# A change to a kernel

A Trainium2 kernel in Tile for eight cores. Each change is traced through the code before it is run; then its result is given, and at the end why.

## The inputs

From the reference program:

~~~python
kernel_name = 'mk_adaln_ffn_d2_seqx_r4_14c0d7'
~~~

The reference program's inputs, by name, type and shape, before any split over the cores:

~~~text
x: bfloat16 [8, 256, 256]
cond_8: bfloat16 [8, 8]
L0_cond_W_base: bfloat16 [256, 256]
L0_cond_b_base: bfloat16 [256]
L0_cond_As: bfloat16 [8, 16, 256]
L0_cond_Bs: bfloat16 [8, 256, 16]
L0_ffn_ln_g: bfloat16 [256]
L0_ffn_ln_b: bfloat16 [256]
L0_ffn_aw1: bfloat16 [256, 1024]
L0_ffn_ab1: bfloat16 [1024]
L0_ffn_aw2: bfloat16 [1024, 256]
L0_ffn_ab2: bfloat16 [256]
L0_ffn_gate_w: bfloat16 [256, 6]
L0_ffn_gate_b: bfloat16 [6]
L0_ffn_ew1: bfloat16 [6, 256, 512]
L0_ffn_eb1: bfloat16 [6, 512]
L0_ffn_ew2: bfloat16 [6, 512, 256]
L0_ffn_eb2: bfloat16 [6, 256]
L0_ffn_gens: bfloat16 [4, 256, 256]
L0_ffn_gc_w: bfloat16 [512, 1]
L0_ffn_gc_b: bfloat16 [1]
L1_cond_weight: bfloat16 [8, 256, 256]
L1_cond_mask: bfloat16 [256, 256]
L1_cond_bias: bfloat16 [256]
L1_ffn_router_w: bfloat16 [256, 14]
L1_ffn_rms_w: bfloat16 [14, 256]
L1_ffn_w1: bfloat16 [14, 256, 512]
L1_ffn_w2: bfloat16 [14, 512, 256]
L1_ffn_rms_w_s: bfloat16 [2, 256]
L1_ffn_w1_s: bfloat16 [2, 256, 512]
L1_ffn_w2_s: bfloat16 [2, 512, 256]
~~~

## The kernel

This version passes the check below. Parts that the changes do not touch are left out, as marked.

~~~python
import concourse.bass as bass
import concourse.tile as tile
from concourse import mybir
from concourse.masks import make_identity
from concourse.kernels.custom_comms.mesh import tile_mesh_allgather_device
F32 = mybir.dt.float32
BF = mybir.dt.bfloat16
AF = mybir.ActivationFunctionType
OP = mybir.AluOpType
GROUPS = [list(range(8))]
SQUARINGS = 5
def input_shard_spec():
    return {
        "x": (("core_a", "core_b", "hbm"), None, None),
        "cond_8": (("core_a", "core_b", "hbm"), None),
        "L0_ffn_gens": (("core_a", "core_b"), None, None),
    }
def kernel(tc, ins, outs):
    nc = tc.nc
    out = outs[0]
    ins = {k: v[:] for k, v in ins.items()}
    from contextlib import ExitStack
    with ExitStack() as ctx:
        cst = ctx.enter_context(tc.sbuf_pool(name="cst", bufs=1))
        wrk = ctx.enter_context(tc.sbuf_pool(name="wrk", bufs=2))
        psH = ctx.enter_context(tc.psum_pool(name="psH", bufs=5))
        psO = ctx.enter_context(tc.psum_pool(name="psO", bufs=3))
        psM = psO
        def ct(shape, dt, name):
            return cst.tile(shape, dt, name=name, tag=name)
        ident = ct([128, 128], BF, "ident")
# ... lines 32 to 34 left out
        vp = nc.vector.partition_id()
        vch = vp % 2
        vtr = (vp // 2 + 1) % 2
# ... lines 38 to 44 left out
        wb_sb = ct([128, 2, 256], BF, "wb_sb")
# ... lines 46 to 51 left out
        rowb = ct([128, 1280], BF, "rowb")
# ... lines 53 to 55 left out
        eb2p = ct([128, 256], BF, "eb2p")
        nc.vector.memset(eb2p[:], 0.0)
        sel0 = ct([128, 128], BF, "sel0")
# ... lines 59 to 68 left out
        gw = ct([128, 2, 6], BF, "gw")
# ... lines 70 to 80 left out
        lw = ct([128, 8, 2, 256], BF, "lw")
        msk = ct([128, 2, 256], BF, "msk")
# ... lines 83 to 100 left out
        DEPTH = 4
        hist = []
        for dst, src in big:
            i_ = nc.sync.dma_start(out=dst, in_=src)
            if len(hist) >= DEPTH:
                tc.add_manual_dep(i_.ins, hist[-DEPTH].ins.name, mybir.DependencyInfo(mybir.DependencyClass.Sync, mybir.DependencyReason.DATA), reason="pace")
# ... lines 107 to 116 left out
        nc.gpsimd.dma_start(out=rw[:], in_=ins["L1_ffn_router_w"].rearrange("(c p) e -> p c e", p=128))
        def mm(o, l, r, s, e):
            nc.tensor.matmul(o, lhsT=l, rhs=r, start=s, stop=e)
        def tps(dst, src):
            nc.tensor.transpose(dst, src, ident[:])
        def copy_v(dst, src):
            nc.vector.tensor_copy(dst, src)
        def copy_s(dst, src):
            nc.scalar.copy(dst, src)
        def transpose256(src, name):
            ps = psM.tile([128, 2, 256], BF, name=name, tag="o")
            for c in range(2):
                for m in range(2):
                    tps(ps[:, c, m * 128:(m + 1) * 128], src[:, m, c * 128:(c + 1) * 128])
            return ps
        sc = 2.0 ** -SQUARINGS
        def ew(name, tag=None, bufs=1):
            return cst.tile([128, 2, 2, 256], BF, name=name, tag=tag or name, bufs=bufs)
        def sst(o, a, s, b):
            nc.vector.scalar_tensor_tensor(out=o, in0=a, scalar=s, in1=b, op0=OP.mult, op1=OP.add)
        A = ew("A")
        A4 = ew("A4")
        iblk = ct([128, 2, 256], BF, "iblk")
        def expm_start():
            nc.vector.tensor_scalar(out=A[:, :, 0], in0=g_sb[:], scalar1=sc, scalar2=None, op0=OP.mult)
            ps = transpose256(g_sb, "ps_gT")
            nc.vector.tensor_scalar(out=A[:, :, 1], in0=ps[:], scalar1=sc, scalar2=None, op0=OP.mult)
            nc.vector.tensor_scalar(out=A4[:, :, 0, :], in0=A[:, :, 0, :], scalar1=4.0, scalar2=None, op0=OP.mult)
            nc.gpsimd.memset(iblk[:], 0.0)
            for m in range(2):
                nc.gpsimd.tensor_copy(iblk[:, m, m * 128:(m + 1) * 128], ident[:])
        def prod(X, Ys, name):
            p_ = [psH.tile([128, 256], F32, name=f"{name}{m}", tag="h") for m in range(2)]
            for m in range(2):
                for k in range(2):
                    for n, Y in enumerate(Ys):
                        mm(p_[m][:], X[:, k, 1, m * 128:(m + 1) * 128], Y[:, k, 0, :],
                           k == 0 and n == 0, k == 1 and n == len(Ys) - 1)
            return p_
        def twin(X, name):
            pt = psM.tile([128, 2, 256], BF, name=name, tag="o")
            for m in range(2):
                for c in range(2):
                    tps(pt[:, c, m * 128:(m + 1) * 128], X[:, m, 0, c * 128:(c + 1) * 128])
            for c in range(2):
                nc.scalar.copy(X[:, c, 1, :], pt[:, c, :])
        def expm():
            p_ = prod(A, [A], "ps_a2")
            a2 = ew("a2")
            for m in range(2):
                nc.vector.tensor_copy(a2[:, m, 0, :], p_[m][:])
            yield
            twin(a2, "ps_a2T")
            W = cst.tile([128, 2, 256], F32, name="W", tag="W")
            sst(W[:], a2[:, :, 0], 0.5, A[:, :, 0])
            yield
            p_ = prod(a2, [A4, a2], "ps_y")
            E = ew("E0", "xe", 2)
            for m in range(2):
                sst(E[:, m, 0, :], p_[m][:], 1.0 / 24, W[:, m, :])
            yield
            twin(E, "ps_ET")
            yield
            for s in range(SQUARINGS - 1):
                p_ = prod(E, [E], f"ps_s{s}")
                nE = ew(f"E{s + 1}", "xe", 2)
                for m in range(2):
                    sst(nE[:, m, 0, :], E[:, m, 0, :], 2.0, p_[m][:])
                yield
                twin(nE, f"ps_E{s}T")
                E = nE
                yield
            selL = ct([128, 2, 128], BF, "selL")
            selR = ct([128, 2, 256], BF, "selR")
            q_ = ct([128, 256], F32, "q_")
            nc.vector.tensor_copy(selL[:], E[:].rearrange("p k i (c f) -> p k (i c) f", f=128)[:, :, bass.ds((1 - vtr) * 2 + vch, 1), :].rearrange("p k a f -> p k (a f)"))
            nc.vector.tensor_copy(selR[:], E[:, :, bass.ds(vtr, 1), :].rearrange("p k a f -> p k (a f)"))
            sst(q_[:], E[:].rearrange("p k i f -> p (k i) f")[:, bass.ds(vch * 2 + vtr, 1), :].rearrange("p a f -> p (a f)"), 2.0,
                iblk[:, bass.ds(vch, 1), :].rearrange("p a f -> p (a f)"))
            yield
            pl_ = psH.tile([128, 256], F32, name="ps_last", tag="h")
            for k in range(2):
                mm(pl_[:], selL[:, k, :], selR[:, k, :], k == 0, k == 1)
            emine = ct([128, 256], BF, "emine")
            nc.vector.tensor_tensor(out=emine[:], in0=pl_[:], in1=q_[:], op=OP.add)
            tile_mesh_allgather_device(tc, eall[:], emine[:], "R p f -> S p R f", replica_groups=GROUPS)
            yield
        eall = ct([128, 8, 256], BF, "eall")
        xT = ct([128, 2, 256], BF, "xT")
        wbT = ct([128, 2, 256], BF, "wbT")
# ... lines 207 to 212 left out
        nhalf = ct([128, 1], F32, "nhalf")
        nc.vector.memset(nhalf[:], -0.5)
        def cond_ab():
            ps = psM.tile([128, 2, 128], BF, name="ps_as", tag="o")
            for c in range(2):
                tps(ps[:, c, :], as_sb[:, c * 128:(c + 1) * 128])
            copy_s(asT[:], ps[:])
            ps = psM.tile([128, 2, 128], BF, name="ps_bs", tag="o")
            for c in range(2):
                tps(ps[:, c, :], bs_sb[:, c].rearrange("p e r -> p (e r)"))
            nc.scalar.mul(wer2[:], wer[:], 2.0)
            copy_s(bsT[:], ps[:].rearrange("p a b -> p (a b)"))
        def cond_h():
            ps = psM.tile([128, 256], F32, name="ps_h", tag="o")
            for c in range(2):
                mm(ps[:], asT[:, c, :], xT[:, c, :], c == 0, c == 1)
            nc.scalar.mul(hT[:], ps[:], wer2[:])
        def small_a():
            ps = psM.tile([128, 128], BF, name="ps_rowsA", tag="o")
            tps(ps[:], rowsA[:])
            copy_v(cpk[:], ps[:, 0:16])
        st = [dict(), dict()]
        def l0_head(t):
            S = st[t]
            ts = slice(t * 128, (t + 1) * 128)
            py = psO.tile([128, 256], F32, name=f"py{t}", tag="o")
            for c in range(2):
                mm(py[:], xT[:, c, ts], wbT[:, c, :], c == 0, False)
            mm(py[:], hT[:, ts], bsT[:], False, False)
            mm(py[:], sel0[:], rowb[:, 0:256], False, True)
            yield
            bst = wrk.tile([128, 6], F32, name="bst", tag="bst")
            nc.vector.bn_stats(bst[:], py[:])
            mv = ct([128, 2], F32, f"mv{t}")
            nc.vector.bn_aggr(mv[:], bst[:])
            rstd = ct([128, 1], F32, f"rstd{t}")
            nc.vector.tensor_scalar(out=rstd[:], in0=mv[:, 1:2], scalar1=1e-5, scalar2=None, op0=OP.add)
            nc.gpsimd.tensor_tensor(out=rstd[:], in0=rstd[:], in1=nhalf[:], op=OP.pow)
            yield
            z = wrk.tile([128, 256], BF, name="z", tag="z")
            nc.vector.tensor_scalar(out=z[:], in0=py[:], scalar1=mv[:, 0:1], scalar2=rstd[:], op0=OP.subtract, op1=OP.mult)
            res = ct([128, 256], F32, f"res{t}")
            nc.vector.tensor_tensor(out=res[:], in0=py[:], in1=x_sb[:, t, :], op=OP.add)
            yield
            pz = psM.tile([128, 2, 128], BF, name=f"pz{t}", tag="o")
            xn = ct([128, 2, 128], BF, f"xn{t}")
            for c in range(2):
                tps(pz[:, c, :], z[:, c * 128:(c + 1) * 128])
            for c in range(2):
                nc.vector.tensor_scalar(out=xn[:, c, :], in0=pz[:, c, :], scalar1=cpk[:, c:c + 1], scalar2=cpk[:, 2 + c:3 + c], op0=OP.mult, op1=OP.add)
            S["xn"], S["res"], S["mv"], S["rstd"] = xn, res, mv, rstd
            yield
        vv = ct([128, 2, 12], BF, "vv")
        kk = ct([128, 3, 6], F32, "kk")
        def hilo(dst, src_f32, n):
            nc.vector.tensor_copy(dst[..., 0:n], src_f32)
            nc.vector.tensor_tensor(out=dst[..., n:2 * n], in0=src_f32, in1=dst[..., 0:n], op=OP.subtract)
        def router_consts():
            ggf = ct([128, 2, 6], F32, "ggf")
            for c in range(2):
                nc.vector.tensor_scalar(out=ggf[:, c, :], in0=gw[:, c, :], scalar1=cpk[:, c:c + 1], scalar2=None, op0=OP.mult)
            gg = ct([128, 2, 12], BF, "gg")
            hilo(gg, ggf[:], 6)
            bb = ct([128, 2, 3, 128], BF, "bb")
            for c in range(2):
                nc.gpsimd.tensor_copy(bb[:, c, 0, :], cpk[:, 12 + c:13 + c].to_broadcast([128, 128]))
                nc.gpsimd.memset(bb[:, c, 1, :], 1.0)
                nc.gpsimd.tensor_copy(bb[:, c, 2, :], cpk[:, 2 + c:3 + c].to_broadcast([128, 128]))
            yield
            ps = psM.tile([128, 12], F32, name="ps_u", tag="o")
            for c in range(2):
                mm(ps[:], bs_sb[:, c].rearrange("p e r -> p (e r)"), gg[:, c, :], c == 0, c == 1)
            uf = ct([128, 6], F32, "uf")
            copy_v(uf[:], ps[:, 0:6])
            nc.vector.tensor_tensor(out=uf[:], in0=uf[:], in1=ps[:, 6:12], op=OP.add)
            nc.vector.tensor_scalar(out=uf[:], in0=uf[:], scalar1=wer2[:], scalar2=None, op0=OP.mult)
            uu = ct([128, 12], BF, "uu")
            hilo(uu, uf[:], 6)
            yield
            vf = ct([128, 2, 6], F32, "vf")
            ps = psM.tile([128, 2, 12], F32, name="ps_v", tag="o")
            for k in range(2):
                for c in range(2):
                    mm(ps[:, k, :], wb_sb[:, c, k * 128:(k + 1) * 128], gg[:, c, :], c == 0, False)
                mm(ps[:, k, :], as_sb[:, k * 128:(k + 1) * 128], uu[:], False, True)
            copy_v(vf[:], ps[:, :, 0:6])
            nc.vector.tensor_tensor(out=vf[:], in0=vf[:], in1=ps[:, :, 6:12], op=OP.add)
            hilo(vv, vf[:], 6)
            yield
            ps = psM.tile([128, 3, 12], F32, name="ps_k", tag="o")
            for j in range(2):
                for c in range(2):
                    mm(ps[:, j, :], bb[:, c, j, :], gg[:, c, :], c == 0, c == 1)
            for c in range(2):
                mm(ps[:, 2, 0:6], bb[:, c, 2, :], gw[:, c, :], c == 0, False)
            mm(ps[:, 2, 0:6], sel0[:], rowb[:, 1024:1030], False, True)
            copy_v(kk[:], ps[:, :, 0:6])
            nc.vector.tensor_tensor(out=kk[:, 0:2, :], in0=kk[:, 0:2, :], in1=ps[:, 0:2, 6:12], op=OP.add)
            yield
        def l0_router(t):
            S = st[t]
            ts = slice(t * 128, (t + 1) * 128)
            mv, rstd = S["mv"], S["rstd"]
            pl = psM.tile([128, 12], F32, name=f"pl{t}", tag="o")
            for c in range(2):
                mm(pl[:], xT[:, c, ts], vv[:, c, :], c == 0, c == 1)
            lg = ct([128, 8], F32, f"lg{t}")
            nc.vector.memset(lg[:, 6:8], -1e30)
            tmp = wrk.tile([128, 6], F32, name="ltmp", tag="ltmp")
            nc.vector.tensor_tensor(out=tmp[:], in0=pl[:, 0:6], in1=kk[:, 0, :], op=OP.add)
            nc.vector.tensor_tensor(out=tmp[:], in0=tmp[:], in1=pl[:, 6:12], op=OP.add)
            tm2 = wrk.tile([128, 6], F32, name="ltm2", tag="ltm2")
            nc.vector.tensor_scalar(out=tm2[:], in0=kk[:, 1, :], scalar1=mv[:, 0:1], scalar2=None, op0=OP.mult)
            nc.vector.tensor_tensor(out=tmp[:], in0=tmp[:], in1=tm2[:], op=OP.subtract)
            nc.vector.scalar_tensor_tensor(out=lg[:, 0:6], in0=tmp[:], scalar=rstd[:], in1=kk[:, 2, :], op0=OP.mult, op1=OP.add)
            m8 = wrk.tile([128, 8], F32, name="m8", tag="m8")
            nc.vector.max(m8[:], lg[:])
            d = wrk.tile([128, 1], F32, name="d", tag="d")
            nc.vector.tensor_tensor(out=d[:], in0=m8[:, 0:1], in1=m8[:, 1:2], op=OP.subtract)
            th = wrk.tile([128, 1], F32, name="th", tag="th")
            nc.scalar.activation(th[:], d[:], AF.Tanh, scale=0.5)
            yield
            w2_ = wrk.tile([128, 1], F32, name="w2_", tag="w2_")
            nc.vector.tensor_scalar(out=w2_[:], in0=th[:], scalar1=-0.5, scalar2=0.5, op0=OP.mult, op1=OP.add)
            ge2 = wrk.tile([128, 6], F32, name="ge2", tag="ge2")
            nc.vector.tensor_scalar(out=ge2[:], in0=lg[:, 0:6], scalar1=m8[:, 1:2], scalar2=w2_[:], op0=OP.is_ge, op1=OP.mult)
            ge1 = wrk.tile([128, 6], F32, name="ge1", tag="ge1")
            nc.vector.tensor_scalar(out=ge1[:], in0=lg[:, 0:6], scalar1=m8[:, 0:1], scalar2=th[:], op0=OP.is_ge, op1=OP.mult)
            wf = ct([128, 6], F32, f"wf{t}")
            nc.vector.tensor_tensor(out=wf[:], in0=ge1[:], in1=ge2[:], op=OP.add)
            wp = ct([128, 128], BF, f"wp{t}")
            nc.gpsimd.memset(wp[:], 0.0)
            copy_v(wp[:, 0:6], wf[:])
            yield
            pwT = psM.tile([128, 128], BF, name=f"pwT{t}", tag="o")
            tps(pwT[:], wp[:])
            wT = ct([128, 128], BF, f"wT{t}")
            copy_v(wT[:], pwT[:])
            S["wf"], S["wT"] = wf, wT
            yield
        def gelu_chunks(hh, p_, cols, j0, n):
            for j in range(n):
                nc.scalar.activation(hh[:, j0 + j, :], p_[:, j, :], AF.Gelu, bias=cols[:, j:j + 1])
        def l0_ffn(t):
            S = st[t]
            xn = S["xn"]
            ah = wrk.tile([128, 8, 128], BF, name="ah", tag="ah")
            acc = ct([128, 256], F32, f"macc{t}")
            nb = ct([128, 256], BF, f"nb{t}")
            S["nb"] = nb
            hid = {}
            def first(u):
                p_ = psH.tile([128, 4, 128], F32, name=f"ph{t}{u}", tag="h")
                for j in range(4):
                    for c in range(2):
                        w = aw1[:, c, (u * 4 + j) * 128:(u * 4 + j + 1) * 128] if u < 2 else ew1[u - 2][:, c, j * 128:(j + 1) * 128]
                        mm(p_[:, j, :], w, xn[:, c, :], c == 0, c == 1)
                if u < 2:
                    gelu_chunks(ah, p_, cpk[:, 4 + u * 4:8 + u * 4], u * 4, 4)
                else:
                    hid[u] = wrk.tile([128, 4, 128], BF, name="hh", tag="hh", bufs=4)
                    gelu_chunks(hid[u], p_, cpb[:, (u - 2) * 4:(u - 2) * 4 + 4], 0, 4)
            def second(u):
                if u == 0:
                    S["pa"] = psO.tile([128, 256], F32, name=f"pa{t}", tag="o")
                if u < 2:
                    pa = S["pa"]
                    for j in range(4):
                        mm(pa[:], ah[:, u * 4 + j, :], aw2[:, u * 4 + j, :], u == 0 and j == 0, False)
                    if u == 1:
                        mm(pa[:], sel0[:], rowb[:, 768:1024], False, True)
                        ab = ct([128, 256], F32, f"ab{t}")
                        copy_v(ab[:], pa[:])
                        ra = ct([128, 256], F32, f"ra{t}")
                        nc.vector.tensor_tensor(out=ra[:], in0=pa[:], in1=S["res"][:], op=OP.add)
                        S["ab"], S["ra"] = ab, ra
                        pw = psO.tile([128, 256], F32, name=f"pm{t}", tag="o")
                        mm(pw[:], S["wT"][:], eb2p[:], True, True)
                        copy_v(acc[:], pw[:])
                    return
                e = u - 2
                po = psO.tile([128, 256], F32, name=f"pmo{t}{e}", tag="o")
                for j in range(4):
                    mm(po[:], hid[u][:, j, :], ew2[e][:, j, :], j == 0, j == 3)
                dst = nb if e == 5 else acc
                nc.vector.scalar_tensor_tensor(out=dst[:], in0=po[:], scalar=S["wf"][:, e:e + 1], in1=acc[:], op0=OP.mult, op1=OP.add)
            first(0)
            yield
            first(1)
            yield
            for u in range(8):
                if u + 2 < 8:
                    first(u + 2)
                    yield
                second(u)
                yield
        def small_b():
            ps = psM.tile([128, 128], BF, name="ps_rowsB", tag="o")
            tps(ps[:], rowsB[:])
            copy_v(cpb[:], ps[:, 0:56])
        cbf = ct([128, 8], F32, "cbf")
        gcbh = ct([128, 1], F32, "gcbh")
        gcB = ct([128, 2, 256], BF, "gcB")
        def gate_consts():
            nc.vector.tensor_scalar(out=gcbh[:], in0=gcb[:], scalar1=0.5, scalar2=None, op0=OP.mult)
            ps = psM.tile([128, 2, 256], F32, name="ps_gc", tag="o")
            mm(ps[:].rearrange("p a b -> p (a b)"), sel0[:], rowg[:], True, True)
            copy_s(gcB[:], ps[:])
        rr = ct([128, 2, 257], BF, "rr")
        def rotation():
            def pr(L, R, name):
                p_ = psH.tile([128, 2, 256], F32, name=name, tag="h")
                for m in range(2):
                    for k in range(2):
                        mm(p_[:, m, :], L(k)[:, m * 128:(m + 1) * 128], R(k), k == 0 and m == 0, k == 1 and m == 1)
                return p_
            r01T = ct([128, 2, 256], BF, "r01T")
            r23 = ct([128, 2, 256], BF, "r23")
            a_ = pr(lambda k: eall[:, 2 + k, :], lambda k: eall[:, k, :], "ps_r01")
            b_ = pr(lambda k: eall[:, 4 + k, :], lambda k: eall[:, 6 + k, :], "ps_r23")
            copy_s(r01T[:], a_[:])
            copy_v(r23[:], b_[:])
            yield
            c_ = pr(lambda k: r01T[:, k, :], lambda k: r23[:, k, :], "ps_r")
            copy_v(rr[:, :, 0:256], c_[:])
            rg = ct([128, 2], F32, "rg")
            junk = ct([128, 256], F32, "rgj")
            for k in range(2):
                nc.vector.tensor_tensor_reduce(out=junk[:], in0=c_[:, k, :], in1=gcB[:, 1, :], scale=1.0, scalar=0.0, op0=OP.mult, op1=OP.add, accum_out=rg[:, k:k + 1])
            copy_v(rr[:, :, 256:257], rg[:].unsqueeze(2))
            yield
        def gate_pre(t):
            S = st[t]
            la = ct([128, 1], F32, f"la{t}")
            junk = wrk.tile([128, 256], F32, name="laj", tag="laj")
            nc.vector.tensor_tensor_reduce(out=junk[:], in0=S["ab"][:], in1=gcB[:, 0, :], scale=0.5, scalar=gcbh[:], op0=OP.mult, op1=OP.add, accum_out=la[:])
            S["la"] = la
        def l0_tail(t):
            S = st[t]
            nb = S["nb"]
            pn = psM.tile([128, 2, 128], BF, name=f"pnT{t}", tag="o")
            for c in range(2):
                tps(pn[:, c, :], nb[:, c * 128:(c + 1) * 128])
            nT = ct([128, 2, 128], BF, f"nT{t}")
            copy_v(nT[:], pn[:])
            yield
            pd = psM.tile([128, 257], F32, name=f"pd{t}", tag="o")
            for c in range(2):
                mm(pd[:], nT[:, c, :], rr[:, c, :], c == 0, c == 1)
            th = wrk.tile([128, 1], F32, name="gth", tag="gth")
            nc.scalar.activation(th[:], pd[:, 256:257], AF.Tanh, bias=S["la"][:], scale=0.5)
            df = wrk.tile([128, 256], F32, name="df", tag="df")
            nc.vector.tensor_tensor(out=df[:], in0=pd[:, 0:256], in1=S["ab"][:], op=OP.subtract)
            yield
            g = wrk.tile([128, 1], F32, name="gg_", tag="gg_")
            nc.vector.tensor_scalar(out=g[:], in0=th[:], scalar1=0.5, scalar2=0.5, op0=OP.mult, op1=OP.add)
            x1b = wrk.tile([128, 256], BF, name="x1b", tag="x1b")
            nc.vector.scalar_tensor_tensor(out=x1b[:], in0=df[:], scalar=g[:], in1=S["ra"][:], op0=OP.mult, op1=OP.add)
            x1 = ct([128, 256], F32, f"x1{t}")
            nc.vector.scalar_tensor_tensor(out=x1[:], in0=df[:], scalar=g[:], in1=S["ra"][:], op0=OP.mult, op1=OP.add)
            yield
            px = psM.tile([128, 2, 128], BF, name=f"pxT{t}", tag="o")
            for c in range(2):
                tps(px[:, c, :], x1b[:, c * 128:(c + 1) * 128])
            x1T = ct([128, 2, 128], BF, f"x1T{t}")
            copy_v(x1T[:], px[:])
            S["x1"], S["x1T"] = x1, x1T
            yield
        wbt = ct([128, 2, 256], BF, "wbt")
        def l1_weights():
            copy_v(cbf[:], cb[:])
            acc = ct([128, 2, 256], F32, "wacc")
            nc.vector.tensor_scalar(out=acc[:], in0=lw[:, 0], scalar1=cbf[:, 0:1], scalar2=None, op0=OP.mult)
            for g in range(1, 8):
                yield
                nc.vector.scalar_tensor_tensor(out=acc[:], in0=lw[:, g], scalar=cbf[:, g:g + 1], in1=acc[:], op0=OP.mult, op1=OP.add)
            wbo = ct([128, 2, 256], BF, "wbo")
            nc.vector.tensor_tensor(out=wbo[:], in0=acc[:], in1=msk[:], op=OP.mult)
            yield
            copy_v(wbt[:], transpose256(wbo, "ps_wbt")[:])
            yield
        def scaled(t, e):
            k = 52 + e * 2 if e < 2 else 24 + (e - 2) * 2
            xs = wrk.tile([128, 2, 128], BF, name="xs", tag="xs", bufs=4)
            xh = st[t]["xh"]
            nc.vector.tensor_scalar(out=xs[:, 0, :], in0=xh[:, 0, :], scalar1=cpb[:, k:k + 1], scalar2=None, op0=OP.mult)
            nc.gpsimd.tensor_scalar(out=xs[:, 1, :], in0=xh[:, 1, :], scalar1=cpb[:, k + 1:k + 2], scalar2=None, op0=OP.mult)
            return xs
        def l1_head(t):
            S = st[t]
            py = psM.tile([128, 256], F32, name=f"py1{t}", tag="o")
            for c in range(2):
                mm(py[:], S["x1T"][:, c, :], wbt[:, c, :], c == 0, False)
            mm(py[:], sel0[:], rowb[:, 256:512], False, True)
            junk = wrk.tile([128, 256], BF, name="junk", tag="junk")
            ms = ct([128, 1], F32, f"ms{t}")
            nc.scalar.activation(junk[:], py[:], AF.Square, accum_out=ms[:])
            yield
            nc.vector.tensor_scalar(out=ms[:], in0=ms[:], scalar1=1.0 / 256, scalar2=1.1920929e-07, op0=OP.mult, op1=OP.add)
            rs = ct([128, 1], F32, f"rs{t}")
            nc.gpsimd.tensor_tensor(out=rs[:], in0=ms[:], in1=nhalf[:], op=OP.pow)
            yield
            yield
            z = wrk.tile([128, 256], BF, name="z1", tag="z")
            nc.vector.tensor_scalar(out=z[:], in0=py[:], scalar1=rs[:], scalar2=None, op0=OP.mult)
            yield
            pz = psM.tile([128, 2, 128], BF, name=f"pz1{t}", tag="o")
            for c in range(2):
                tps(pz[:, c, :], z[:, c * 128:(c + 1) * 128])
            xh = ct([128, 2, 128], BF, f"xh{t}")
            copy_v(xh[:], pz[:])
            S["xh"] = xh
            S["ms"], S["rs"] = ms, rs
            yield
        def l1_router(t):
            S = st[t]
            xh, ms, rs = S["xh"], S["ms"], S["rs"]
            pl = psM.tile([128, 14], F32, name=f"pl1{t}", tag="o")
            for c in range(2):
                mm(pl[:], xh[:, c, :], rw[:, c, :], c == 0, c == 1)
            sd = wrk.tile([128, 1], F32, name="sd", tag="sd")
# ... lines 534 to 536 left out
            m8 = wrk.tile([128, 8], F32, name="m81", tag="m8")
# ... lines 538 to 540 left out
            dd = wrk.tile([128, 15], F32, name="dd", tag="dd")
            nc.vector.tensor_scalar(out=dd[:], in0=lg[:, 0:15], scalar1=m8[:, 0:1], scalar2=-0.5, op0=OP.subtract, op1=OP.mult)
            u = wrk.tile([128, 15], F32, name="u", tag="u")
            nc.scalar.activation(u[:], dd[:], AF.Tanh)
            yield
            den = wrk.tile([128, 15], F32, name="den", tag="den")
            nc.vector.tensor_scalar(out=den[:], in0=u[:], scalar1=1.0, scalar2=None, op0=OP.add)
            nc.vector.reciprocal(den[:], den[:])
            num = wrk.tile([128, 15], F32, name="num", tag="num")
            nc.vector.tensor_scalar(out=num[:], in0=u[:], scalar1=-1.0, scalar2=1.0, op0=OP.mult, op1=OP.add)
            ex = wrk.tile([128, 15], F32, name="ex", tag="ex")
            nc.vector.tensor_tensor(out=ex[:], in0=num[:], in1=den[:], op=OP.mult)
            zs = wrk.tile([128, 1], F32, name="zs", tag="zs")
            nc.vector.reduce_sum(zs[:], ex[:, 0:14], axis=mybir.AxisListType.X)
            s1_ = wrk.tile([128, 1], F32, name="s1_", tag="s1_")
# ... lines 556 to 558 left out
            mk = wrk.tile([128, 14], F32, name="mk", tag="mk")
# ... lines 560 to 564 left out
        def l1_ffn(t):
            S = st[t]
            acc = ct([128, 256], F32, f"acc{t}")
            xs, hid = {}, {}
            def first(e):
                p_ = psH.tile([128, 4, 128], F32, name=f"p1h{t}{e}", tag="h")
                for j in range(4):
                    for c in range(2):
                        mm(p_[:, j, :], w1[e][:, c, j * 128:(j + 1) * 128], xs[e][:, c, :], c == 0, c == 1)
                hid[e] = wrk.tile([128, 4, 128], BF, name="h1", tag="hh", bufs=4)
                nc.scalar.activation(hid[e][:], p_[:], AF.Silu)
            def second(e):
                if e != 1:
                    S["po"] = psO.tile([128, 256], F32, name=f"po{t}{e}", tag="o")
                po = S["po"]
                for j in range(4):
                    mm(po[:], hid[e][:, j, :], w2[e][:, j, :], e != 1 and j == 0, e >= 1 and j == 3)
                if e == 1:
                    nc.vector.tensor_tensor(out=acc[:], in0=po[:], in1=S["x1"][:], op=OP.add)
                elif e >= 2:
                    S["fin"] = acc if e < 15 else ct([128, 256], BF, f"fin{t}")
                    nc.vector.scalar_tensor_tensor(out=S["fin"][:], in0=po[:], scalar=S["wt"][:, e - 2:e - 1], in1=acc[:], op0=OP.mult, op1=OP.add)
# ... lines 587 to 603 left out
            yield
        def seq(*gens):
            for g in gens:
                if isinstance(g, int):
                    for _ in range(g):
                        yield
                else:
                    yield from g
        def call(f, *a):
            f(*a)
            yield
        def lazy(f, *a):
            yield from f(*a)
        def step(*gens):
            for g in gens:
                next(g, None)
        def run(main, *sides):
            for _ in main:
                step(*sides)
        def drain(*gens):
            for g in gens:
                for _ in g:
                    pass
        def rowsT():
            small_a()
            yield
        with tc.manual_schedule(engines={mybir.EngineType.PE, mybir.EngineType.Activation, mybir.EngineType.DVE, mybir.EngineType.Pool}):
            expm_start()
            copy_s(xT[:], transpose256(x_sb, "ps_xT")[:])
            copy_s(wbT[:], transpose256(wb_sb, "ps_wbT")[:])
            X = expm()
            H0, H1 = l0_head(0), l0_head(1)
            cond_ab()
            step(X)
            cond_h()
            step(X)
            step(H0)
            small_a()
            step(H0, X, H1, H0, H1, X, H0, X, H1, H0, X, H1)
            RC = seq(lazy(router_consts), lazy(l0_router, 0), lazy(l0_router, 1))
            step(RC, X, RC, H1, X)
            small_b()
            side = seq(call(gate_consts), 6, call(gate_pre, 0))
            LW = seq(9, l1_weights())
            run(l0_ffn(0), X, RC, side, LW)
# ... lines 649 to 658 left out
~~~

## The check

Each version is built for the chip and then run in the instruction-level simulator with its race detector on. The run must end, and the outputs must be finite and agree with the reference within bounds. A version can fail by a data race, a semaphore race, a deadlock, NaN or inf, wrong values, a read of memory that it has not written, or a refusal by the build. The simulator fills memory that was never written with NaN and refuses most reads of bytes that still belong to an earlier tile. Tile gives a tile its slot at its first write; tiles of one tag take their slots in the order in which the code first writes them, while other ready work may be reordered; a deadlock over slots is found when the kernel is built.

## Change 1, to the kernel above

~~~diff
--- before.py
+++ after.py
@@ -23,8 +23,8 @@
     with ExitStack() as ctx:
         cst = ctx.enter_context(tc.sbuf_pool(name="cst", bufs=1))
         wrk = ctx.enter_context(tc.sbuf_pool(name="wrk", bufs=2))
-        psH = ctx.enter_context(tc.psum_pool(name="psH", bufs=5))
-        psO = ctx.enter_context(tc.psum_pool(name="psO", bufs=3))
+        psH = ctx.enter_context(tc.psum_pool(name="psH", bufs=4))
+        psO = ctx.enter_context(tc.psum_pool(name="psO", bufs=4))
         psM = psO
         def ct(shape, dt, name):
             return cst.tile(shape, dt, name=name, tag=name)
@@ -32,9 +32,6 @@
         make_identity(nc, ident[:])
         warm = ct([128, 1], F32, "warm")
         nc.vector.memset(warm[:], 0.0)
-        vp = nc.vector.partition_id()
-        vch = vp % 2
-        vtr = (vp // 2 + 1) % 2
         wer = ct([128, 1], BF, "wer")
         nc.gpsimd.dma_start(out=wer[:], in_=ins["cond_8"][0].unsqueeze(1).to_broadcast([8, 16]).unsqueeze(2))
         r2 = lambda ap: ap.rearrange("(c p) -> c p", p=128)
@@ -137,21 +134,25 @@
         A = ew("A")
         A4 = ew("A4")
         iblk = ct([128, 2, 256], BF, "iblk")
+        idn = {k: ct([128, 128], BF, f"id{k}") for k in (2, 12, 24)}
+        core = {}
         def expm_start():
             nc.vector.tensor_scalar(out=A[:, :, 0], in0=g_sb[:], scalar1=sc, scalar2=None, op0=OP.mult)
             ps = transpose256(g_sb, "ps_gT")
             nc.vector.tensor_scalar(out=A[:, :, 1], in0=ps[:], scalar1=sc, scalar2=None, op0=OP.mult)
             nc.vector.tensor_scalar(out=A4[:, :, 0, :], in0=A[:, :, 0, :], scalar1=4.0, scalar2=None, op0=OP.mult)
+            for k in (12, 24, 2):
+                nc.gpsimd.tensor_scalar(out=idn[k][:], in0=ident[:], scalar1=float(k), scalar2=None, op0=OP.mult)
             nc.gpsimd.memset(iblk[:], 0.0)
             for m in range(2):
                 nc.gpsimd.tensor_copy(iblk[:, m, m * 128:(m + 1) * 128], ident[:])
-        def prod(X, Ys, name):
+        def prod(X, Ys, name, adds=(), adds1=()):
             p_ = [psH.tile([128, 256], F32, name=f"{name}{m}", tag="h") for m in range(2)]
             for m in range(2):
-                for k in range(2):
-                    for n, Y in enumerate(Ys):
-                        mm(p_[m][:], X[:, k, 1, m * 128:(m + 1) * 128], Y[:, k, 0, :],
-                           k == 0 and n == 0, k == 1 and n == len(Ys) - 1)
+                ops = [(X[:, k, 1, m * 128:(m + 1) * 128], Y[:, k, 0, :]) for k in range(2) for Y in Ys]
+                ops += [(w[:], Z[:, m, 0, :]) for w, Z in tuple(adds) + (tuple(adds1) if m else ())]
+                for n, (l, r) in enumerate(ops):
+                    mm(p_[m][:], l, r, n == 0, n == len(ops) - 1)
             return p_
         def twin(X, name):
             pt = psM.tile([128, 2, 256], BF, name=name, tag="o")
@@ -163,29 +164,28 @@
         def expm():
             p_ = prod(A, [A], "ps_a2")
             a2 = ew("a2")
-            for m in range(2):
-                nc.vector.tensor_copy(a2[:, m, 0, :], p_[m][:])
+            copy_v(a2[:, 0, 0, :], p_[0][:])
+            copy_s(a2[:, 1, 0, :], p_[1][:])
             yield
             twin(a2, "ps_a2T")
-            W = cst.tile([128, 2, 256], F32, name="W", tag="W")
-            sst(W[:], a2[:, :, 0], 0.5, A[:, :, 0])
-            yield
-            p_ = prod(a2, [A4, a2], "ps_y")
+            yield
+            p_ = prod(a2, [A4, a2], "ps_y", adds=((idn[24], A), (idn[12], a2)))
             E = ew("E0", "xe", 2)
-            for m in range(2):
-                sst(E[:, m, 0, :], p_[m][:], 1.0 / 24, W[:, m, :])
+            nc.vector.tensor_scalar(out=E[:, 0, 0, :], in0=p_[0][:], scalar1=1.0 / 24, scalar2=None, op0=OP.mult)
+            nc.scalar.mul(E[:, 1, 0, :], p_[1][:], 1.0 / 24)
             yield
             twin(E, "ps_ET")
             yield
             for s in range(SQUARINGS - 1):
-                p_ = prod(E, [E], f"ps_s{s}")
+                p_ = prod(E, [E], f"ps_s{s}", adds1=((idn[2], E),))
                 nE = ew(f"E{s + 1}", "xe", 2)
-                for m in range(2):
-                    sst(nE[:, m, 0, :], E[:, m, 0, :], 2.0, p_[m][:])
+                sst(nE[:, 0, 0, :], E[:, 0, 0, :], 2.0, p_[0][:])
+                copy_s(nE[:, 1, 0, :], p_[1][:])
                 yield
                 twin(nE, f"ps_E{s}T")
                 E = nE
                 yield
+            vch, vtr = core["ch"], core["tr"]
             selL = ct([128, 2, 128], BF, "selL")
             selR = ct([128, 2, 256], BF, "selR")
             q_ = ct([128, 256], F32, "q_")
@@ -212,11 +212,12 @@
         cpb = ct([128, 56], F32, "cpb")
         nhalf = ct([128, 1], F32, "nhalf")
         nc.vector.memset(nhalf[:], -0.5)
-        def cond_ab():
+        def cond_a():
             ps = psM.tile([128, 2, 128], BF, name="ps_as", tag="o")
             for c in range(2):
                 tps(ps[:, c, :], as_sb[:, c * 128:(c + 1) * 128])
             copy_s(asT[:], ps[:])
+        def cond_b():
             ps = psM.tile([128, 2, 128], BF, name="ps_bs", tag="o")
             for c in range(2):
                 tps(ps[:, c, :], bs_sb[:, c].rearrange("p e r -> p (e r)"))
@@ -232,6 +233,8 @@
             tps(ps[:], rowsA[:])
             copy_v(cpk[:], ps[:, 0:16])
         st = [dict(), dict()]
+        mv2 = ct([128, 2, 2], F32, "mv2")
+        rstd2 = ct([128, 2], F32, "rstd2")
         def l0_head(t):
             S = st[t]
             ts = slice(t * 128, (t + 1) * 128)
@@ -243,14 +246,15 @@
             yield
             bst = wrk.tile([128, 6], F32, name="bst", tag="bst")
             nc.vector.bn_stats(bst[:], py[:])
-            mv = ct([128, 2], F32, f"mv{t}")
-            nc.vector.bn_aggr(mv[:], bst[:])
-            rstd = ct([128, 1], F32, f"rstd{t}")
-            nc.vector.tensor_scalar(out=rstd[:], in0=mv[:, 1:2], scalar1=1e-5, scalar2=None, op0=OP.add)
-            nc.gpsimd.tensor_tensor(out=rstd[:], in0=rstd[:], in1=nhalf[:], op=OP.pow)
+            mv = mv2[:, t, :]
+            nc.vector.bn_aggr(mv, bst[:])
+            rstd = rstd2[:, t:t + 1]
+            S["mv"] = mv
+            nc.vector.tensor_scalar(out=rstd, in0=mv[:, 1:2], scalar1=1e-5, scalar2=None, op0=OP.add)
+            nc.gpsimd.tensor_tensor(out=rstd, in0=rstd, in1=nhalf[:], op=OP.pow)
             yield
             z = wrk.tile([128, 256], BF, name="z", tag="z")
-            nc.vector.tensor_scalar(out=z[:], in0=py[:], scalar1=mv[:, 0:1], scalar2=rstd[:], op0=OP.subtract, op1=OP.mult)
+            nc.vector.tensor_scalar(out=z[:], in0=py[:], scalar1=mv[:, 0:1], scalar2=rstd, op0=OP.subtract, op1=OP.mult)
             res = ct([128, 256], F32, f"res{t}")
             nc.vector.tensor_tensor(out=res[:], in0=py[:], in1=x_sb[:, t, :], op=OP.add)
             yield
@@ -260,24 +264,25 @@
                 tps(pz[:, c, :], z[:, c * 128:(c + 1) * 128])
             for c in range(2):
                 nc.vector.tensor_scalar(out=xn[:, c, :], in0=pz[:, c, :], scalar1=cpk[:, c:c + 1], scalar2=cpk[:, 2 + c:3 + c], op0=OP.mult, op1=OP.add)
-            S["xn"], S["res"], S["mv"], S["rstd"] = xn, res, mv, rstd
+            S["xn"], S["res"] = xn, res
             yield
         vv = ct([128, 2, 12], BF, "vv")
         kk = ct([128, 3, 6], F32, "kk")
         def hilo(dst, src_f32, n):
             nc.vector.tensor_copy(dst[..., 0:n], src_f32)
             nc.vector.tensor_tensor(out=dst[..., n:2 * n], in0=src_f32, in1=dst[..., 0:n], op=OP.subtract)
-        def router_consts():
+        def routers():
             ggf = ct([128, 2, 6], F32, "ggf")
             for c in range(2):
                 nc.vector.tensor_scalar(out=ggf[:, c, :], in0=gw[:, c, :], scalar1=cpk[:, c:c + 1], scalar2=None, op0=OP.mult)
-            gg = ct([128, 2, 12], BF, "gg")
-            hilo(gg, ggf[:], 6)
             bb = ct([128, 2, 3, 128], BF, "bb")
             for c in range(2):
                 nc.gpsimd.tensor_copy(bb[:, c, 0, :], cpk[:, 12 + c:13 + c].to_broadcast([128, 128]))
                 nc.gpsimd.memset(bb[:, c, 1, :], 1.0)
                 nc.gpsimd.tensor_copy(bb[:, c, 2, :], cpk[:, 2 + c:3 + c].to_broadcast([128, 128]))
+            yield
+            gg = ct([128, 2, 12], BF, "gg")
+            hilo(gg, ggf[:], 6)
             yield
             ps = psM.tile([128, 12], F32, name="ps_u", tag="o")
             for c in range(2):
@@ -285,9 +290,19 @@
             uf = ct([128, 6], F32, "uf")
             copy_v(uf[:], ps[:, 0:6])
             nc.vector.tensor_tensor(out=uf[:], in0=uf[:], in1=ps[:, 6:12], op=OP.add)
+            yield
+            ps = psM.tile([128, 3, 12], F32, name="ps_k", tag="o")
+            for j in range(2):
+                for c in range(2):
+                    mm(ps[:, j, :], bb[:, c, j, :], gg[:, c, :], c == 0, c == 1)
+            for c in range(2):
+                mm(ps[:, 2, 0:6], bb[:, c, 2, :], gw[:, c, :], c == 0, False)
+            mm(ps[:, 2, 0:6], sel0[:], rowb[:, 1024:1030], False, True)
             nc.vector.tensor_scalar(out=uf[:], in0=uf[:], scalar1=wer2[:], scalar2=None, op0=OP.mult)
+            copy_v(kk[:], ps[:, :, 0:6])
             uu = ct([128, 12], BF, "uu")
             hilo(uu, uf[:], 6)
+            nc.vector.tensor_tensor(out=kk[:, 0:2, :], in0=kk[:, 0:2, :], in1=ps[:, 0:2, 6:12], op=OP.add)
             yield
             vf = ct([128, 2, 6], F32, "vf")
             ps = psM.tile([128, 2, 12], F32, name="ps_v", tag="o")
@@ -295,60 +310,71 @@
                 for c in range(2):
                     mm(ps[:, k, :], wb_sb[:, c, k * 128:(k + 1) * 128], gg[:, c, :], c == 0, False)
                 mm(ps[:, k, :], as_sb[:, k * 128:(k + 1) * 128], uu[:], False, True)
+            yield
             copy_v(vf[:], ps[:, :, 0:6])
             nc.vector.tensor_tensor(out=vf[:], in0=vf[:], in1=ps[:, :, 6:12], op=OP.add)
+            yield
             hilo(vv, vf[:], 6)
             yield
-            ps = psM.tile([128, 3, 12], F32, name="ps_k", tag="o")
-            for j in range(2):
+            while "mv" not in st[1]:
+                yield
+            mv, rstd = mv2, rstd2
+            pl = psM.tile([128, 2, 12], F32, name="pl", tag="o")
+            for t in range(2):
                 for c in range(2):
-                    mm(ps[:, j, :], bb[:, c, j, :], gg[:, c, :], c == 0, c == 1)
-            for c in range(2):
-                mm(ps[:, 2, 0:6], bb[:, c, 2, :], gw[:, c, :], c == 0, False)
-            mm(ps[:, 2, 0:6], sel0[:], rowb[:, 1024:1030], False, True)
-            copy_v(kk[:], ps[:, :, 0:6])
-            nc.vector.tensor_tensor(out=kk[:, 0:2, :], in0=kk[:, 0:2, :], in1=ps[:, 0:2, 6:12], op=OP.add)
-            yield
-        def l0_router(t):
-            S = st[t]
-            ts = slice(t * 128, (t + 1) * 128)
-            mv, rstd = S["mv"], S["rstd"]
-            pl = psM.tile([128, 12], F32, name=f"pl{t}", tag="o")
-            for c in range(2):
-                mm(pl[:], xT[:, c, ts], vv[:, c, :], c == 0, c == 1)
-            lg = ct([128, 8], F32, f"lg{t}")
-            nc.vector.memset(lg[:, 6:8], -1e30)
-            tmp = wrk.tile([128, 6], F32, name="ltmp", tag="ltmp")
-            nc.vector.tensor_tensor(out=tmp[:], in0=pl[:, 0:6], in1=kk[:, 0, :], op=OP.add)
-            nc.vector.tensor_tensor(out=tmp[:], in0=tmp[:], in1=pl[:, 6:12], op=OP.add)
-            tm2 = wrk.tile([128, 6], F32, name="ltm2", tag="ltm2")
-            nc.vector.tensor_scalar(out=tm2[:], in0=kk[:, 1, :], scalar1=mv[:, 0:1], scalar2=None, op0=OP.mult)
-            nc.vector.tensor_tensor(out=tmp[:], in0=tmp[:], in1=tm2[:], op=OP.subtract)
-            nc.vector.scalar_tensor_tensor(out=lg[:, 0:6], in0=tmp[:], scalar=rstd[:], in1=kk[:, 2, :], op0=OP.mult, op1=OP.add)
-            m8 = wrk.tile([128, 8], F32, name="m8", tag="m8")
-            nc.vector.max(m8[:], lg[:])
-            d = wrk.tile([128, 1], F32, name="d", tag="d")
-            nc.vector.tensor_tensor(out=d[:], in0=m8[:, 0:1], in1=m8[:, 1:2], op=OP.subtract)
-            th = wrk.tile([128, 1], F32, name="th", tag="th")
+                    mm(pl[:, t, :], xT[:, c, t * 128:(t + 1) * 128], vv[:, c, :], c == 0, c == 1)
+            bc = lambda ap: ap.unsqueeze(2).to_broadcast([128, 2, 6])
+            kb = lambda j: kk[:, j:j + 1, :].to_broadcast([128, 2, 6])
+            def tt(o, a, b_, op):
+                nc.vector.tensor_tensor(out=o, in0=a, in1=b_, op=op)
+            tm2 = ct([128, 2, 6], F32, "ltm2")
+            tt(tm2[:], kb(1), bc(mv[:, :, 0]), OP.mult)
+            lg = ct([128, 2, 8], F32, "lg0")
+            nc.vector.memset(lg[:, :, 6:8], -1e30)
+            tt(tm2[:], kb(0), tm2[:], OP.subtract)
+            yield
+            tmp = ct([128, 2, 6], F32, "ltmp")
+            tt(tmp[:], pl[:, :, 0:6], tm2[:], OP.add)
+            tt(tmp[:], tmp[:], pl[:, :, 6:12], OP.add)
+            yield
+            tt(tmp[:], tmp[:], bc(rstd[:]), OP.mult)
+            tt(lg[:, :, 0:6], tmp[:], kb(2), OP.add)
+            yield
+            m8 = ct([128, 2, 8], F32, "m8")
+            for t in range(2):
+                nc.vector.max(m8[:, t, :], lg[:, t, :])
+            yield
+            d = ct([128, 2], F32, "d")
+            tt(d[:], m8[:, :, 0], m8[:, :, 1], OP.subtract)
+            th = ct([128, 2], F32, "th")
             nc.scalar.activation(th[:], d[:], AF.Tanh, scale=0.5)
-            yield
-            w2_ = wrk.tile([128, 1], F32, name="w2_", tag="w2_")
+            ge1 = ct([128, 2, 6], F32, "ge1")
+            ge2 = ct([128, 2, 6], F32, "ge2")
+            tt(ge1[:], lg[:, :, 0:6], bc(m8[:, :, 0]), OP.is_ge)
+            tt(ge2[:], lg[:, :, 0:6], bc(m8[:, :, 1]), OP.is_ge)
+            yield
+            w2_ = ct([128, 2], F32, "w2_")
             nc.vector.tensor_scalar(out=w2_[:], in0=th[:], scalar1=-0.5, scalar2=0.5, op0=OP.mult, op1=OP.add)
-            ge2 = wrk.tile([128, 6], F32, name="ge2", tag="ge2")
-            nc.vector.tensor_scalar(out=ge2[:], in0=lg[:, 0:6], scalar1=m8[:, 1:2], scalar2=w2_[:], op0=OP.is_ge, op1=OP.mult)
-            ge1 = wrk.tile([128, 6], F32, name="ge1", tag="ge1")
-            nc.vector.tensor_scalar(out=ge1[:], in0=lg[:, 0:6], scalar1=m8[:, 0:1], scalar2=th[:], op0=OP.is_ge, op1=OP.mult)
-            wf = ct([128, 6], F32, f"wf{t}")
-            nc.vector.tensor_tensor(out=wf[:], in0=ge1[:], in1=ge2[:], op=OP.add)
-            wp = ct([128, 128], BF, f"wp{t}")
+            tt(ge1[:], ge1[:], bc(th[:]), OP.mult)
+            yield
+            wf = ct([128, 2, 6], F32, "wf")
+            tt(ge2[:], ge2[:], bc(w2_[:]), OP.mult)
+            tt(wf[:], ge1[:], ge2[:], OP.add)
+            for t in range(2):
+                st[t]["wf"] = wf[:, t, :]
+            wp = ct([128, 2, 128], BF, "wp")
             nc.gpsimd.memset(wp[:], 0.0)
-            copy_v(wp[:, 0:6], wf[:])
-            yield
-            pwT = psM.tile([128, 128], BF, name=f"pwT{t}", tag="o")
-            tps(pwT[:], wp[:])
-            wT = ct([128, 128], BF, f"wT{t}")
+            yield
+            copy_v(wp[:, :, 0:6], wf[:])
+            yield
+            yield
+            pwT = psM.tile([128, 2, 128], BF, name="pwT", tag="o")
+            for t in range(2):
+                tps(pwT[:, t, :], wp[:, t, :])
+            wT = ct([128, 2, 128], BF, "wT")
             copy_v(wT[:], pwT[:])
-            S["wf"], S["wT"] = wf, wT
+            for t in range(2):
+                st[t]["wT"] = wT[:, t, :]
             yield
         def gelu_chunks(hh, p_, cols, j0, n):
             for j in range(n):
@@ -384,18 +410,22 @@
                         ab = ct([128, 256], F32, f"ab{t}")
                         copy_v(ab[:], pa[:])
                         ra = ct([128, 256], F32, f"ra{t}")
-                        nc.vector.tensor_tensor(out=ra[:], in0=pa[:], in1=S["res"][:], op=OP.add)
+                        nc.gpsimd.tensor_tensor(out=ra[:], in0=ab[:], in1=S["res"][:], op=OP.add)
                         S["ab"], S["ra"] = ab, ra
-                        pw = psO.tile([128, 256], F32, name=f"pm{t}", tag="o")
-                        mm(pw[:], S["wT"][:], eb2p[:], True, True)
-                        copy_v(acc[:], pw[:])
                     return
                 e = u - 2
                 po = psO.tile([128, 256], F32, name=f"pmo{t}{e}", tag="o")
                 for j in range(4):
                     mm(po[:], hid[u][:, j, :], ew2[e][:, j, :], j == 0, j == 3)
                 dst = nb if e == 5 else acc
-                nc.vector.scalar_tensor_tensor(out=dst[:], in0=po[:], scalar=S["wf"][:, e:e + 1], in1=acc[:], op0=OP.mult, op1=OP.add)
+                if e == 0:
+                    nc.vector.tensor_scalar(out=acc[:], in0=po[:], scalar1=S["wf"][:, 0:1], scalar2=None, op0=OP.mult)
+                else:
+                    nc.vector.scalar_tensor_tensor(out=dst[:], in0=po[:], scalar=S["wf"][:, e:e + 1], in1=acc[:], op0=OP.mult, op1=OP.add)
+                if e == 3:
+                    pw = psO.tile([128, 256], F32, name=f"pm{t}", tag="o")
+                    mm(pw[:], S["wT"], eb2p[:], True, True)
+                    nc.vector.tensor_tensor(out=acc[:], in0=pw[:], in1=acc[:], op=OP.add)
             first(0)
             yield
             first(1)
@@ -434,11 +464,12 @@
             copy_v(r23[:], b_[:])
             yield
             c_ = pr(lambda k: r01T[:, k, :], lambda k: r23[:, k, :], "ps_r")
-            copy_v(rr[:, :, 0:256], c_[:])
+            copy_s(rr[:, :, 0:256], c_[:])
+            yield
             rg = ct([128, 2], F32, "rg")
             junk = ct([128, 256], F32, "rgj")
             for k in range(2):
-                nc.vector.tensor_tensor_reduce(out=junk[:], in0=c_[:, k, :], in1=gcB[:, 1, :], scale=1.0, scalar=0.0, op0=OP.mult, op1=OP.add, accum_out=rg[:, k:k + 1])
+                nc.vector.tensor_tensor_reduce(out=junk[:], in0=rr[:, k, 0:256], in1=gcB[:, 1, :], scale=1.0, scalar=0.0, op0=OP.mult, op1=OP.add, accum_out=rg[:, k:k + 1])
             copy_v(rr[:, :, 256:257], rg[:].unsqueeze(2))
             yield
         def gate_pre(t):
@@ -469,7 +500,8 @@
             x1b = wrk.tile([128, 256], BF, name="x1b", tag="x1b")
             nc.vector.scalar_tensor_tensor(out=x1b[:], in0=df[:], scalar=g[:], in1=S["ra"][:], op0=OP.mult, op1=OP.add)
             x1 = ct([128, 256], F32, f"x1{t}")
-            nc.vector.scalar_tensor_tensor(out=x1[:], in0=df[:], scalar=g[:], in1=S["ra"][:], op0=OP.mult, op1=OP.add)
+            nc.gpsimd.tensor_scalar(out=x1[:], in0=df[:], scalar1=g[:], scalar2=None, op0=OP.mult)
+            S["x1t"] = x1
             yield
             px = psM.tile([128, 2, 128], BF, name=f"pxT{t}", tag="o")
             for c in range(2):
@@ -481,15 +513,23 @@
         wbt = ct([128, 2, 256], BF, "wbt")
         def l1_weights():
             copy_v(cbf[:], cb[:])
-            acc = ct([128, 2, 256], F32, "wacc")
-            nc.vector.tensor_scalar(out=acc[:], in0=lw[:, 0], scalar1=cbf[:, 0:1], scalar2=None, op0=OP.mult)
-            for g in range(1, 8):
+            acc = [ct([128, 2, 256], F32, f"wacc{i}") for i in range(2)]
+            tmpw = ct([128, 2, 256], F32, "tmpw")
+            nc.gpsimd.tensor_scalar(out=acc[0][:], in0=lw[:, 0], scalar1=cbf[:, 0:1], scalar2=None, op0=OP.mult)
+            for g in range(1, 3):
+                nc.gpsimd.tensor_scalar(out=tmpw[:], in0=lw[:, g], scalar1=cbf[:, g:g + 1], scalar2=None, op0=OP.mult)
+                nc.gpsimd.tensor_tensor(out=acc[0][:], in0=acc[0][:], in1=tmpw[:], op=OP.add)
+            nc.vector.tensor_scalar(out=acc[1][:], in0=lw[:, 3], scalar1=cbf[:, 3:4], scalar2=None, op0=OP.mult)
+            for g in range(4, 8):
                 yield
-                nc.vector.scalar_tensor_tensor(out=acc[:], in0=lw[:, g], scalar=cbf[:, g:g + 1], in1=acc[:], op0=OP.mult, op1=OP.add)
+                nc.vector.scalar_tensor_tensor(out=acc[1][:], in0=lw[:, g], scalar=cbf[:, g:g + 1], in1=acc[1][:], op0=OP.mult, op1=OP.add)
+            yield
+            nc.vector.tensor_tensor(out=acc[1][:], in0=acc[1][:], in1=acc[0][:], op=OP.add)
+            yield
             wbo = ct([128, 2, 256], BF, "wbo")
-            nc.vector.tensor_tensor(out=wbo[:], in0=acc[:], in1=msk[:], op=OP.mult)
-            yield
-            copy_v(wbt[:], transpose256(wbo, "ps_wbt")[:])
+            nc.vector.tensor_tensor(out=wbo[:], in0=acc[1][:], in1=msk[:], op=OP.mult)
+            yield
+            copy_s(wbt[:], transpose256(wbo, "ps_wbt")[:])
             yield
         def scaled(t, e):
             k = 52 + e * 2 if e < 2 else 24 + (e - 2) * 2
@@ -513,6 +553,7 @@
             nc.gpsimd.tensor_tensor(out=rs[:], in0=ms[:], in1=nhalf[:], op=OP.pow)
             yield
             yield
+            nc.gpsimd.tensor_tensor(out=S["x1"][:], in0=S["x1"][:], in1=S["ra"][:], op=OP.add)
             z = wrk.tile([128, 256], BF, name="z1", tag="z")
             nc.vector.tensor_scalar(out=z[:], in0=py[:], scalar1=rs[:], scalar2=None, op0=OP.mult)
             yield
@@ -628,24 +669,32 @@
             small_a()
             yield
         with tc.manual_schedule(engines={mybir.EngineType.PE, mybir.EngineType.Activation, mybir.EngineType.DVE, mybir.EngineType.Pool}):
+            vp = nc.vector.partition_id()
+            core["ch"] = vp % 2
+            core["tr"] = (vp // 2 + 1) % 2
+            wz = ct([128, 512], BF, "wz")
+            nc.vector.memset(wz[:], 0.0)
+            pz_ = psO.tile([128, 512], F32, name="ps_warm", tag="o")
+            for _ in range(4):
+                mm(pz_[:], wz[:, 0:128], wz[:], True, True)
             expm_start()
             copy_s(xT[:], transpose256(x_sb, "ps_xT")[:])
-            copy_s(wbT[:], transpose256(wb_sb, "ps_wbT")[:])
             X = expm()
             H0, H1 = l0_head(0), l0_head(1)
-            cond_ab()
+            RC = routers()
+            cond_a()
             step(X)
+            copy_s(wbT[:], transpose256(wb_sb, "ps_wbT")[:])
+            cond_b()
             cond_h()
-            step(X)
-            step(H0)
+            step(X, H0, X, H0, H1)
             small_a()
-            step(H0, X, H1, H0, H1, X, H0, X, H1, H0, X, H1)
-            RC = seq(lazy(router_consts), lazy(l0_router, 0), lazy(l0_router, 1))
-            step(RC, X, RC, H1, X)
-            small_b()
-            side = seq(call(gate_consts), 6, call(gate_pre, 0))
+            step(X, RC, H1, X, RC, H0, RC, X, H0, RC, H1, RC, X)
+            F = l0_ffn(0)
+            side = seq(call(small_b), call(gate_consts), 6, call(gate_pre, 0))
             LW = seq(9, l1_weights())
-            run(l0_ffn(0), X, RC, side, LW)
+            step(F, H1, RC, F)
+            run(F, X, RC, RC, side, LW)
             drain(X, RC, side)
             T0 = seq(1, rotation(), l0_tail(0), l1_head(0))
             side = seq(6, call(gate_pre, 1))
~~~

### Trace

1. The hunks in order.
- Pools: `psH` goes from 5 to 4 buffers and `psO` from 3 to 4.
- `partition_id` values move from `vp`/`vch`/`vtr` at the top into `core`, filled inside the manual schedule.
- `expm_start` adds `idn` tiles 2, 12 and 24, scaled on GpSimd. `prod` gains `adds` and `adds1`.
- `expm` drops `W`, adds identity matmuls, and splits evacuation between VectorE and ScalarE.
- `cond_ab` is split into `cond_a` and `cond_b`.
- `l0_head` writes slices of shared `mv2` and `rstd2`.
- `router_consts` and two `l0_router` calls merge into `routers`, with two-token tiles.
- `second` moves `ra` to GpSimd and `pw` to expert 3; expert 0 now initialises `acc`.
- `rotation` reads `rr` instead of PSUM for the gate dot product.
- `l0_tail` and `l1_head` form `x1` in two GpSimd steps. `l1_weights` uses two accumulators.
- The driver adds warm-up matmuls, steps `F` early, puts `small_b` into `side`, and steps `RC` twice per trip.

2. Pool totals: 4 + 4 = 8 banks, and the largest PSUM tile is [128, 512] F32, which is 2048 bytes, one bank. The Trainium skill's PSUM page gives 8 banks of 2 KiB per partition. It fits.

3. Do the `o` slots jam in the prelude? First writes run `ps_warm`, `ps_gT`, `ps_xT`, `ps_as`, `ps_wbT`, `ps_bs`, `ps_h`, `ps_a2T`, `py0`, `py1`, `ps_rowsA`, `ps_ET`, `ps_u`, `ps_E0T`, `pz0`, `ps_k`, `ps_v`. Only `py0` and `py1` live across several steps. `py0` is last read in the third step of `H0`, before `ps_u`; `py1` is last read in the third step of `H1`, before `ps_v`. All others are evacuated where they are written. At most about three are live against four slots. `ps_v` stays open across one yield and is read at the sixth `RC` step, with `pz1` between: two live. No cycle.

4. The `h` slots: `prod` writes two tiles, and both are read in the same generator step. `first` writes one, which its gelu reads at once. Four slots are enough for the printed part.

5. `prod` arithmetic. For `ps_y`, `24*A + 12*a2 + a2(4A + a2)`, scaled by 1/24, gives A + a2/2 + A³/6 + A⁴/24, the same as `W` plus `p/24`. In the squarings, half 0 adds 2E on VectorE and half 1 adds `idn[2]` times `E[:, 1, 0, :]` on TensorE. The start and stop flags are `n == 0` and `n == len(ops) - 1`, so each group has one start. The `idn` tiles are written in `expm_start`, before any use.

6. `core["ch"]` and `core["tr"]` are set before `X` is created, and `expm` reads them only after its squarings. The names resolve.

7. Does `cond_h` read a written `hT` input? `asT` comes from `cond_a`, `wer2` from `cond_b`, and `xT` from the copy before. `wbT` is copied before the first `H0` step. These close.

8. `H0` steps: two in `step(X, H0, X, H0, H1)` and two in the next line, four in all, so `S["xn"]` is set before `F` starts. `H1` has three by then and takes its fourth in `step(F, H1, RC, F)`. `S["mv"]` of token 1 is set in `H1`'s second step, so the `while` loop in `routers` does not spin.

9. `RC` counts: five steps, then one in `step(F, H1, RC, F)`, then two per trip. Segment 14 sets `st[t]["wf"]`, at trip 4 of the run; segment 17 sets `wT`, at trip 6. Expert 0's `second(2)` comes at trip 6, after trip 4. Expert 3's `second(5)` comes at trip 12. The names exist in time.

10. `F` counts. The first `next` runs `first(0)`, whose bias is `cpk[:, 4:8]`. The second `next`, in the same `step`, runs `first(1)` with `cpk[:, 8:12]`. `small_a()` writes `cpk[:]` earlier, so both are sound.

11. What does the third `next` of `F` do? It belongs to `run(F, X, RC, RC, side, LW)`, where the body is `for _ in main: step(*sides)`. The main generator moves first. In `l0_ffn`, the loop has u = 0, and `if u + 2 < 8: first(u + 2)` calls `first(2)` before the yield. There u = 2, so the branch taken is `gelu_chunks(hid[u], p_, cpb[:, (u - 2) * 4:(u - 2) * 4 + 4], 0, 4)`. ScalarE reads `cpb[:, 0:1]` to `cpb[:, 3:4]` as bias pointers.

12. Who has written `cpb` by then? The printed writer is `copy_v(cpb[:], ps[:, 0:56])` in `small_b`. The old driver called `small_b()` ahead of `run`. The new driver has `side = seq(call(small_b), call(gate_consts), 6, call(gate_pre, 0))`. A generator does nothing until stepped; its first step is in `step(*sides)` of trip 1, after `first(2)` has been emitted. `xs` scaling and the L1 experts also use `cpb`, but later.

13. Could dependency tracking reorder the read behind the write? The read is traced first, so the later copy is ordered after it as a write after a read. ScalarE and VectorE are also under the manual schedule, in emission order. Nothing pulls the copy ahead. The lines around the declaration, 207 to 211, are left out; `cpb` is declared just after them, and the printed lines following it contain no other write. Trip 1 therefore uses a bias from a tile that holds nothing.

14. Would the old order have had this? There `small_b()` preceded the creation of `side` and the whole of `F`, so every `cpb` read followed its copy. Moving `small_b` alone would already break it, since even an unadvanced `F` would reach `first(2)` at trip 3, after trip 1's `small_b`. That last sentence is wrong: with an unadvanced `F` trip 1 is `first(0)`, and `small_b` would run in trip 1, ahead of `first(2)` at trip 3. The fault needs both moves: the two early `F` steps and the deferred `small_b`.

15. Remaining places. `ra` on GpSimd reads `ab` and `res`, both SBUF, as required since GpSimd cannot reach PSUM. `acc` is initialised by expert 0 before experts 1 to 4 add; `pw` is added after expert 3. `rotation` writes `rr[:, :, 0:256]` before the reduce reads it. `x1` gets `df*g` first and `ra` in `l1_head`, before the printed `second(1)` of `l1_ffn` uses it. `l1_weights` sums lw indices 0 to 2 on GpSimd and 3 to 7 on VectorE, then joins them: all eight are covered. `l1_ffn` and `l1_router` are partly left out and are not judged.

16. Weighing: one fault holds on every schedule, the ScalarE bias read of `cpb` in `first(2)` before the only printed writer. It comes in trip 1 of the first FFN run. The forecast is a read of memory never written; the same fault might otherwise show as NaN through the gelu, or as a builder complaint, but the unwritten read is met first.

Verdict before the run: it reads memory that it has not written, or goes out of bounds (chance of passing: 4 in 100).

### Result

The version read memory that it had not written, or went out of bounds.

~~~text
concourse.bass_interp.WorkerFailure: Worker process crashed during simulation: 1 (exit code 1), 2 (exit code 1), 3 (exit code 1), 4 (exit code 1), 5 (exit code 1), 6 (exit code 1), 7 (exit code 1), 8 (exit code 1)
Worker 1 raised RuntimeError: Attempt to read data for sbuf tensor cpb_276 (id: 86) accessed memory that's uninitialized
(The other workers' errors are in this exception's `raised`, and on stderr.)
~~~

## Trying a fix

Steps 11 to 13 found this fault. `cpb_276` in the message is the `cpb` tile that `first(2)` reads as its gelu bias, and the error is worker 1's. A repair must put `small_b()` ahead of `run`; the early `F` steps can stay.

~~~diff
--- before.py
+++ after.py
@@ -692,7 +692,8 @@
             step(X, RC, H1, X, RC, H0, RC, X, H0, RC, H1, RC, X)
             F = l0_ffn(0)
-            side = seq(call(small_b), call(gate_consts), 6, call(gate_pre, 0))
+            side = seq(1, call(gate_consts), 6, call(gate_pre, 0))
             LW = seq(9, l1_weights())
             step(F, H1, RC, F)
+            small_b()
             run(F, X, RC, RC, side, LW)
             drain(X, RC, side)
~~~

All 56 columns of `cpb` are now written before trip 1 emits `first(2)`. `ps_rowsB` takes an `o` slot after `ps_v` and `pz1` have been read, and is evacuated at once, so no slot cycle arises. The 1 in `side` keeps `gate_consts` in trip 2 and `gate_pre` in trip 9, after `ab` exists. The remaining risk is a second fault hidden by the first, chiefly in the driver's left-out tail, where `rotation` has one more yield. Chance of passing: 77 in 100.

The patched version passed the check.

The run confirms that the patched version passes the check; it was not run on a chip. The patch cures the fault: the copy is now issued before its first reader. It gives up only the deferral of `small_b` into `side`. "A repair must put `small_b()` ahead of `run`" is too strong: stepping the sides before the main generator inside `run` would also put the copy first. No run tested the 1 in `side` alone.

## Why change 1 failed

The rule is that a generator's body issues nothing until it is stepped, and that tracking orders accesses as they are traced: a later copy is placed behind an earlier read, never ahead of it. Before the change, the direct call of `small_b()` above `run` protected every `cpb` bias read of the first FFN.

A chip would be harmed (not run): the ScalarE page of the Trainium skill gives `func(scale * in + bias)`, so leftover SBUF bytes would enter the first expert's hidden values as bias.

The trace in hindsight. Steps 11 and 12 decided it, and they hold.

Step 3 is false in "All others are evacuated where they are written": `ps_warm` has no reader at all, and `ps_v` is read a step later, as the step itself then says.

Step 14 is false in "Moving `small_b` alone would already break it", which the step corrects itself.

Step 13 rested partly on left-out lines; the message settles that no unseen line had written the `cpb` bytes read. The patched version passes with the two early `F` steps kept, so those steps alone do not cause the fault.

To carry over. When an initialising call is moved into a lazily stepped generator while its consumer generator is advanced earlier, count the consumer's steps and check that the write is issued before the step that first reads the tile, remembering that `run` advances the main generator before the sides.
